# Expert FFN: down-projection PSUM layout, gate/up completion semaphores and Vector-engine ordering reworked

A Trainium2 kernel in raw Bass, reviewed for correctness before it was run.

## The reference

~~~python
import numpy as np
import jax
import jax.numpy as jnp
def _softmax(x, axis=-1):
    return jax.nn.softmax(x, axis=axis)
def _gelu(x):
    return jax.nn.gelu(x, approximate=True)
def _silu(x):
    return jax.nn.silu(x)
def _sigmoid(x):
    return jax.nn.sigmoid(x)
def _layernorm(x, axis=-1, eps=1e-05):
    m = jnp.mean(x, axis=axis, keepdims=True)
    v = jnp.var(x, axis=axis, keepdims=True)
    return (x - m) / jnp.sqrt(v + eps)
def _scatter_add(tgt, idx, src, axis=0):
    return tgt.at[idx].add(src)
def _segment_sum(src, seg, n):
    return jax.ops.segment_sum(src, seg, n)
kernel_name = 'mk_prb_d1_jaxref_r4_f51648'
def setup_inputs(seed: int=0):
    np.random.seed(seed)
    _w = jnp.asarray
    def _L0_attn_setup():
        import jax, jax.numpy as jnp
        import numpy as np
        D_MODEL = 256
        NHEAD = 16
        HEAD_DIM = D_MODEL // NHEAD
        LN_EPS = 1e-05
        ROPE_BASE = 10000.0
        def _rope_cos_sin(n, head_dim):
            inv_freq = 1.0 / ROPE_BASE ** (jnp.arange(0, head_dim, 2, dtype=jnp.float32) / head_dim)
            t = jnp.arange(n, dtype=jnp.float32)
            freqs = jnp.outer(t, inv_freq)
            return (jnp.cos(freqs), jnp.sin(freqs))
        def _apply_rope(x, cos, sin):
            B, H, N, hd = x.shape
            xr = x.reshape(B, H, N, hd // 2, 2)
            x0, x1 = (xr[..., 0], xr[..., 1])
            c = cos[None, None]
            s = sin[None, None]
            rot = jnp.stack([x0 * c - x1 * s, x0 * s + x1 * c], axis=-1)
            return rot.reshape(B, H, N, hd)
        key = jax.random.key(seed)
        ks = jax.random.split(key, 6)
        D = D_MODEL
        scale = 1.0 / np.sqrt(D)
        x = jax.random.normal(ks[0], (2, 512, D), dtype=jnp.float32)
        Wq = jax.random.normal(ks[1], (D, D), dtype=jnp.float32) * scale
        Wk = jax.random.normal(ks[2], (D, D), dtype=jnp.float32) * scale
        Wv = jax.random.normal(ks[3], (D, D), dtype=jnp.float32) * scale
        Wo = jax.random.normal(ks[4], (D, D), dtype=jnp.float32) * scale
        bq = jnp.zeros((D,), jnp.float32)
        bk = jnp.zeros((D,), jnp.float32)
        bv = jnp.zeros((D,), jnp.float32)
        bo = jnp.zeros((D,), jnp.float32)
        ln_w = jnp.ones((D,), jnp.float32)
        ln_b = jnp.zeros((D,), jnp.float32)
        return {'x': x, 'ln_w': ln_w, 'ln_b': ln_b, 'Wq': Wq, 'bq': bq, 'Wk': Wk, 'bk': bk, 'Wv': Wv, 'bv': bv, 'Wo': Wo, 'bo': bo}
    _L0_attn_in = _L0_attn_setup()
    def _L0_ffn_setup():
        import jax, jax.numpy as jnp
        import numpy as np
        B, S, D = (4, 1024, 256)
        E, I = (8, 512)
        CAPACITY = 2
        K = max(1, int(S / E * CAPACITY))
        key = jax.random.key(seed)
        k1, k2, k3, k4, k5 = jax.random.split(key, 5)
        x = jax.random.normal(k1, (B, S, D), dtype=jnp.float32)
        gate_w = jax.random.normal(k2, (D, E), dtype=jnp.float32) * 0.006
        Wg = jax.random.normal(k3, (E, D, I), dtype=jnp.float32) * 0.02
        Wu = jax.random.normal(k4, (E, D, I), dtype=jnp.float32) * 0.02
        Wd = jax.random.normal(k5, (E, I, D), dtype=jnp.float32) * 0.02
        return {'x': x, 'gate_w': gate_w, 'Wg': Wg, 'Wu': Wu, 'Wd': Wd}
    _L0_ffn_in = _L0_ffn_setup()
    _d = {'L0_attn_x': _L0_attn_in['x'], 'L0_attn_ln_w': _L0_attn_in['ln_w'], 'L0_attn_ln_b': _L0_attn_in['ln_b'], 'L0_attn_Wq': _L0_attn_in['Wq'], 'L0_attn_bq': _L0_attn_in['bq'], 'L0_attn_Wk': _L0_attn_in['Wk'], 'L0_attn_bk': _L0_attn_in['bk'], 'L0_attn_Wv': _L0_attn_in['Wv'], 'L0_attn_bv': _L0_attn_in['bv'], 'L0_attn_Wo': _L0_attn_in['Wo'], 'L0_attn_bo': _L0_attn_in['bo'], 'L0_ffn_gate_w': _L0_ffn_in['gate_w'], 'L0_ffn_Wg': _L0_ffn_in['Wg'], 'L0_ffn_Wu': _L0_ffn_in['Wu'], 'L0_ffn_Wd': _L0_ffn_in['Wd']}
    _x0 = _d['L0_attn_x']
    _d['L0_attn_x'] = jax.random.normal(jax.random.fold_in(jax.random.key(seed), 1), (8, 1024, 256), dtype=_x0.dtype)
    del _x0
    return _d
def reference(L0_attn_x, L0_attn_ln_w, L0_attn_ln_b, L0_attn_Wq, L0_attn_bq, L0_attn_Wk, L0_attn_bk, L0_attn_Wv, L0_attn_bv, L0_attn_Wo, L0_attn_bo, L0_ffn_gate_w, L0_ffn_Wg, L0_ffn_Wu, L0_ffn_Wd):
    def _L0_attn_ref(x, ln_w, ln_b, Wq, bq, Wk, bk, Wv, bv, Wo, bo):
        import jax, jax.numpy as jnp
        import numpy as np
        D_MODEL = 256
        NHEAD = 16
        HEAD_DIM = D_MODEL // NHEAD
        LN_EPS = 1e-05
        ROPE_BASE = 10000.0
        def _rope_cos_sin(n, head_dim):
            inv_freq = 1.0 / ROPE_BASE ** (jnp.arange(0, head_dim, 2, dtype=jnp.float32) / head_dim)
            t = jnp.arange(n, dtype=jnp.float32)
            freqs = jnp.outer(t, inv_freq)
            return (jnp.cos(freqs), jnp.sin(freqs))
        def _apply_rope(x, cos, sin):
            B, H, N, hd = x.shape
            xr = x.reshape(B, H, N, hd // 2, 2)
            x0, x1 = (xr[..., 0], xr[..., 1])
            c = cos[None, None]
            s = sin[None, None]
            rot = jnp.stack([x0 * c - x1 * s, x0 * s + x1 * c], axis=-1)
            return rot.reshape(B, H, N, hd)
        B, N, D = x.shape
        H, hd = (NHEAD, HEAD_DIM)
        mu = jnp.mean(x, axis=-1, keepdims=True)
        var = jnp.mean(jnp.square(x - mu), axis=-1, keepdims=True)
        xn = (x - mu) * jax.lax.rsqrt(var + LN_EPS) * ln_w + ln_b
        def proj(W, b):
            return (xn @ W.T + b).reshape(B, N, H, hd).transpose(0, 2, 1, 3)
        q = proj(Wq, bq)
        k = proj(Wk, bk)
        v = proj(Wv, bv)
        cos, sin = _rope_cos_sin(N, hd)
        q = _apply_rope(q, cos, sin)
        k = _apply_rope(k, cos, sin)
        scores = jnp.einsum('bhqd,bhkd->bhqk', q, k) / jnp.sqrt(jnp.float32(hd))
        attn = jax.nn.softmax(scores, axis=-1)
        out = jnp.einsum('bhqk,bhkd->bhqd', attn, v)
        out = out.transpose(0, 2, 1, 3).reshape(B, N, D)
        return x + out @ Wo.T + bo
    def _L0_ffn_ref(x, gate_w, Wg, Wu, Wd):
        import jax, jax.numpy as jnp
        import numpy as np
        B, S, D = (4, 1024, 256)
        E, I = (8, 512)
        CAPACITY = 2
        K = max(1, int(S / E * CAPACITY))
        logits = jnp.einsum('bsd,de->bse', x, gate_w)
        affinity = jax.nn.softmax(logits, axis=-1)
        affinity_T = jnp.transpose(affinity, (0, 2, 1))
        gating, index = jax.lax.top_k(affinity_T, K)
        b_idx = jnp.arange(x.shape[0])[:, None, None]
        x_sel = x[b_idx, index]
        g = jnp.einsum('bekd,edi->beki', x_sel, Wg)
        u = jnp.einsum('bekd,edi->beki', x_sel, Wu)
        h = jax.nn.silu(g) * u
        out = jnp.einsum('beki,eid->bekd', h, Wd)
        contrib = out * gating[..., None]
        x_out = jnp.zeros_like(x).at[b_idx, index].add(contrib)
        return x_out
    x = L0_attn_x
    xn = _layernorm(x, axis=-1)
    x = x + _L0_attn_ref(xn, L0_attn_ln_w, L0_attn_ln_b, L0_attn_Wq, L0_attn_bq, L0_attn_Wk, L0_attn_bk, L0_attn_Wv, L0_attn_bv, L0_attn_Wo, L0_attn_bo) + _L0_ffn_ref(xn, L0_ffn_gate_w, L0_ffn_Wg, L0_ffn_Wu, L0_ffn_Wd)
    return x
_drawn_inputs = setup_inputs
def setup_inputs(seed=0):
    import zlib
    import numpy as np
    out = dict(_drawn_inputs(seed))
    spreads = {'L0_attn_ln_w': (1.0, 0.6),
     'L0_attn_ln_b': (0.0, 0.43),
     'L0_attn_bq': (0.0, 0.8),
     'L0_attn_bk': (0.0, 0.8),
     'L0_attn_bv': (0.0, 0.537),
     'L0_attn_bo': (0.0, 0.538)}
    factors = {'L0_ffn_gate_w': 8.0, 'L0_ffn_Wg': 8.0, 'L0_ffn_Wu': 8.0, 'L0_ffn_Wd': 8.0}
    for name, (base, spread) in spreads.items():
        noise = np.random.default_rng([zlib.crc32(name.encode()), seed]).standard_normal(out[name].shape)
        drawn = base * np.exp(spread * noise) if base else spread * noise
        out[name] = jnp.asarray(drawn.astype(out[name].dtype))
    for name, factor in factors.items():
        out[name] = (out[name] * factor).astype(out[name].dtype)
    return out
~~~

## The kernel before

This version passed the check below.

Parts that the change does not touch are left out, as marked.

~~~python
from contextlib import ExitStack
import concourse.bass as bass
import numpy as np
from concourse import mybir
ACT = mybir.ActivationFunctionType
ALU = mybir.AluOpType
AX_X = mybir.AxisListType.X
F32 = mybir.dt.float32
F32R = mybir.dt.float32r
BF16 = mybir.dt.bfloat16
U32 = mybir.dt.uint32
P = 128
LN_EPS = 1e-5
NHEAD = 16
NEXPERT = 8
DMA = 16
HPG = 4
KEYS_W = 32
NPART = 3
RUNS = (3, 2, 1)
SCORE_LIMIT = 78.0
VALUE_LIMIT = 32.0
# ... lines 23 to 38 left out
def build(nc, x, ln_w, ln_b, wq_t, wk_t, wv_t, wo_t, bq, bk, bv, bo, gate_w, wg, wu, wd,
          cos, sin, ident, row0, heads, out):
    T, D = x.shape
    NB = 8
    S = T // NB
    TT = S // P
    DC = D // P
    HALF = S // 2
    HT = HALF // P
    HD = D // NHEAD
    HR = HD // 2
    NG = NHEAD // HPG
    KT = S // P
    STEPS = NG * 2 * KT
    ROWS = sum(RUNS) * HD
    SHIFT = ROWS
    FULL = ROWS + NPART
    SCALE = float(HD) ** -0.5
    E = NEXPERT
    CAP = 2 * S // E
    BE = NB * E
    F = wg.shape[2]
    FC = F // P
    q_dram = nc.dram_tensor("q_parts", (NB, NPART, 2, HR, NHEAD, S), BF16).ap()
    k_dram = nc.dram_tensor("k_parts", (NB, NPART, 2, HR, NHEAD, S), BF16).ap()
    shift_dram = nc.dram_tensor("shift_parts", (NB, NG, NPART, HPG * KT, P), BF16).ap()
    o_dram = nc.dram_tensor("o_sums", (NB, 2, NG, HPG, 2, HD, HALF), F32).ap()
    rec_dram = nc.dram_tensor("den_recs", (NB, 2, NHEAD, HALF), F32).ap()
    xn_dram = nc.dram_tensor("xn_rows", (T, D), F32).ap()
    outer = ExitStack()
    with outer:
        def sem(name):
            return outer.enter_context(nc.semaphore(name))
        def keep(name, shape, dt):
            return outer.enter_context(nc.sbuf_tensor(name, shape, dt))
# ... lines 74 to 82 left out
def attention_part(nc, ctx, g):
# ... lines 84 to 89 left out
    def sb(name, shape, dt=F32):
        return ctx.enter_context(nc.sbuf_tensor(name, shape, dt))
    def ps(name, shape):
        return ctx.enter_context(nc.psum_tensor(name, shape, F32))
    def sem(name):
        return ctx.enter_context(nc.semaphore(name))
    w_hi = [sb(f"w_hi{i}", [P, DC, D], F32R) for i in range(4)]
    w_lo = [sb(f"w_lo{i}", [P, DC, D], F32R) for i in range(4)]
    WQ, WK, WV, WO = range(4)
# ... lines 99 to 172 left out
    HPC = P // HD
    CONSTS = 12
    JOB = ((0, 1, 2, 3, 4, 5, 6, 7, 8, 11), (9, 10, 12, 13, 14, 15, 16, 17, 18, 22))
    VJOB = (19, 20, 21, 23)
    V_AFTER = {(1, 8): (0, 1, 2), (1, 9): (3,)}
    PJOB = 24
    JOBS = PJOB + 2
    HJOBS = len(JOB[0])
    LIMIT = (SCORE_LIMIT / SCALE) ** 2
    LIMIT_BITS = int(np.float32(LIMIT).view(np.int32))
    QUARTERS = S // (2 * P)
    PARTS_DMA = 2 * DMA
    STACK_DMA = 2 * len(RUNS) * DMA
    HALF_STEPS = (((5, 6), (7, 8), (9, 10), (11, 12), (13, 14),
# ... lines 187 to 189 left out
    V_STEPS = ((51, 51, 52), (52, 53, 53), (54, 54, 55), (57, 58, 58))
    PEAK_STEP = (60, 61)
    EXTRA_STEP = 54
    assert EXTRA_STEP % 3 == 0 and (STEPS - 1) % 3 == 0
    WO_STEPS = ((11, 12, 13), (14, 15, 16), (37, 38, 39), (40, 41, 42))
    NORM_STEP, ROUTER_STEP, AFFINITY_STEP = (2, 15), (15, 39), (18, 42)
    ROTARY_STEP, PARTS_STEP = ((21, 26), (45, 50)), ((25, 29), (46, 51))
    DEN_STEP, SPLIT_STEP = (3, 24), (9, 34)
    TOP_OPS = 3 * CAP // 8
    raw_weights = [probs[0][:, i, :].rearrange("p (c n) -> p c n", c=DC) for i in range(4)]
    def in_order():
        return sorted(((th, k) for th in range(2) for k in range(HJOBS)), key=lambda tk: JOB[tk[0]][tk[1]])
    def probs_of(s):
        return s % 3 if s < EXTRA_STEP else 1 if s == EXTRA_STEP else (s - EXTRA_STEP - 1) % 3
    def steps_since(s):
        return next(n for n in range(1, STEPS) if probs_of((s - n) % STEPS) == probs_of(s))
    def need(eng, s, value):
        if not isinstance(value, int) or value > 0:
            eng.wait_ge(s, value)
    def hold(eng, s, value):
        need(eng, s, value)
        if not isinstance(value, int):
            eng.sem_inc(passed, 1)
    def scores_wide(eng, b):
        hold(eng, bound_ready, b + 1)
        bits = bound[0:1, b:b + 1] if isinstance(b, int) else bound[0:1, bass.ds(b, 1)]
        return eng.value_load(bits.bitcast(mybir.dt.int32), min_val=0, max_val=2 ** 31 - 1) > LIMIT_BITS
    def passes_on(eng, *counts):
        for s, n in counts:
# ... lines 219 to 221 left out
    def _(sp):
# ... lines 223 to 300 left out
        def attend(b, nxt, prev):
# ... lines 302 to 304 left out
            shift_rows(b, 0, wide)
            if prev is not None:
                store_o(prev, 2 * NG - 1)
                load_sums(prev, 0)
# ... lines 309 to 314 left out
            store_o(b, 1)
            if prev is not None:
                load_sums(prev, 1)
                spread_rec(prev, 1)
            store_o(b, 2)
            if nxt is not None:
                store_parts(nxt, 0)
            hold(sp, exp_done[1], b * STEPS + 4 * KT)
# ... lines 323 to 325 left out
            store_o(b, 4)
            if prev is not None:
                store_y(prev)
                hold(sp, y_out, 2 * DMA * (prev + 1))
            hold(sp, exp_done[1], b * STEPS + 6 * KT)
            shift_rows(b, 3, wide)
            store_o(b, 5)
            if nxt is not None:
                store_parts(nxt, 1)
                first_stack(nxt)
# ... lines 336 to 352 left out
    def _(pool):
# ... lines 354 to 395 left out
        def attend(b, nxt, prev):
            if nxt is not None:
                load_x(nxt, 0)
            set_v(b, 1)
            if nxt is not None:
                deviations(nxt, 0)
            if prev is not None:
                divide(prev, 0)
            if nxt is not None:
                base_rows(nxt, 0)
                load_x(nxt, 1)
            set_v(b, 2)
            if nxt is not None:
                deviations(nxt, 1)
                squares(nxt, 0)
                base_rows(nxt, 1)
            if prev is not None:
                divide(prev, 1)
            set_v(b, 3)
            if nxt is not None:
                squares(nxt, 1)
                hold(pool, side_free, nxt * JOBS + PJOB)
# ... lines 418 to 437 left out
    @block.scalar
    def _(act):
        def router(n, th):
            act.wait_ge(side_free, n * JOBS + JOB[th][4] + 1)
            act.activation(lg_exp[:, :, :], lg[:, :, :], ACT.Exp).then_inc(lg_exped, 1)
        def attend(b, nxt, prev):
            for s in range(STEPS):
                at = b * STEPS + s
                for i in range(2):
                    act.wait_ge(qk_done[i], at + 1)
                    if i == 0:
                        need(act, pv_done, at - steps_since(s) + 1)
                    act.activation(probs[probs_of(s)][:, 2 * i:2 * i + 2, :], score[i][:, :, :], ACT.Exp,
                                   scale=SCALE).then_inc(exp_done[i], 1)
                if nxt is not None and s in ROUTER_STEP:
                    router(nxt, ROUTER_STEP.index(s))
        act.wait_ge(weights_in, 4 * DMA)
        for i in range(4):
            act.copy(w_hi[i][:, :, :], raw_weights[i]).then_inc(weights_high, 1)
        router(0, 0)
        router(0, 1)
        act.wait_ge(weights_split, 1)
        attend(0, 1, None)
        with act.Fori(1, NB - 1) as b:
            attend(b, b + 1, b - 1)
        attend(NB - 1, None, NB - 2)
    @block.tensor
    def _(pe):
        def open_side(n, job):
            need(pe, side_free, n * JOBS + job - 1)
            return side[job % 2]
        def half_job(n, th, k, piece):
            u, job = 2 * n + th, JOB[th][k]
            cols = slice(th * HALF, (th + 1) * HALF)
            bank = open_side(n, job) if piece == 0 else side[job % 2]
            if k < 4:
                src, ready, c = ((xn, xn_ready), (z, z_ready))[k // 2] + (k % 2,)
                pe.wait_ge(ready, u + 1)
                for t in range(piece * HT // 2, (piece + 1) * HT // 2):
                    last = pe.transpose(bank[:, t * P:(t + 1) * P], src[:, t, c * P:(c + 1) * P], ident_sb[:, :])
            elif k == 4:
                for t in range(piece * HT // 2, (piece + 1) * HT // 2):
                    for c in range(DC):
                        last = pe.matmul(bank[:, t * E:(t + 1) * E], xnT[:, c, t * P:(t + 1) * P],
                                         gate_sb[:, c, :], start=c == 0, stop=c == DC - 1)
            elif k == 9:
                pe.wait_ge(sq_ready, u + 1)
                for a in range(2):
                    last = pe.matmul(bank[piece * KEYS_W:(piece + 1) * KEYS_W, :], heads_bf[:, :],
                                     square[2 * piece + a][:, :], start=a == 0, stop=a == 1)
            else:
                w, a = ((WQ, 0), (WQ, 1), (WK, 0), (WK, 1))[k - 5]
                pe.wait_ge(zn_ready, u + 1)
                wt, zt = PASSES(w)[piece]
                for c in range(DC):
                    last = pe.matmul(bank[:, :], wt[:, c, a * P:(a + 1) * P], zt[:, c, cols],
                                     start=piece == 0 and c == 0, stop=piece == 2 and c == DC - 1)
            if piece == len(HALF_STEPS[th][k]) - 1:
                last.then_inc(side_full, 1)
        TILE_PASSES = (((0, 0), (0, 1)), ((0, 2), (1, 0)), ((1, 1), (1, 2)))
        def PASSES(w):
            return (w_hi[w], zn_hi), (w_lo[w], zn_hi), (w_hi[w], zn_lo)
        def v_job(n, pair, piece):
            job = VJOB[pair]
            bank = open_side(n, job) if piece == 0 else side[job % 2]
            pe.wait_ge(zn_ready, 2 * n + 2)
            for t2, i in TILE_PASSES[piece]:
                t, (wt, zt) = 2 * pair + t2, PASSES(WV)[i]
                for c in range(DC):
                    last = pe.matmul(bank[:, t2 * D:(t2 + 1) * D], zt[:, c, t * P:(t + 1) * P], wt[:, c, :],
                                     start=i == 0 and c == 0, stop=i == 2 and c == DC - 1)
            if piece == 2:
                last.then_inc(side_full, 1)
        def peak_job(n, i):
            bank = open_side(n, PJOB + i)
            if i == 0:
                pe.wait_ge(side_free, n * JOBS + PJOB)
            else:
                pe.wait_ge(v_peaked, n + 1)
            for c in range(2):
                last = pe.transpose(bank[0:1, c * P:(c + 1) * P], peaks[:, 2 * i + c:2 * i + c + 1], ident_sb[:, :])
            last.then_inc(side_full, 1)
        def wo_job(d, quarter, piece):
            pe.wait_ge(at_split, QUARTERS * d + quarter + 1)
            if piece == 0 and quarter > 0:
                pe.wait_ge(y_ready, QUARTERS * d + quarter)
            hi, lo = at_hi[quarter % 2], at_lo[quarter % 2]
            for t, i in TILE_PASSES[piece]:
                at, wt = ((hi, w_hi[WO]), (lo, w_hi[WO]), (hi, w_lo[WO]))[i]
                for c in range(DC):
                    last = pe.matmul(wo_ps[:, t, :], at[:, c, t * P:(t + 1) * P], wt[:, c, :],
                                     start=i == 0 and c == 0, stop=i == 2 and c == DC - 1)
            if piece == 2:
                last.then_inc(wo_done, 1)
        def maxima(b, hg, at):
            u, n = b * NG + hg, HPG * KT
            par = hg % 2
            for i in range(2):
                need(pe, exp_done[i], at)
            for k in range(n):
                j, t = k // KT, k % KT
# ... lines 539 to 547 left out
        def pv(s, done, g_half=None, group=None):
# ... lines 549 to 551 left out
            if kt == 0:
                need(pe, o_copied, g_half)
            if s % (2 * KT) == 0:
                pe.wait_ge(v_ones_ready, group + 1)
# ... lines 556 to 566 left out
        def attend(b, nxt, prev):
            wide = scores_wide(pe, b)
            for s in range(STEPS):
# ... lines 570 to 577 left out
                for i in range(2):
                    need(pe, exp_done[i], at)
                    for j in range(2):
                        last = pe.matmul(score[i][:, j, :], k_stack[par][0:FULL, 2 * i + j, kt * P:(kt + 1) * P],
                                         q_stack[par][0:FULL, 2 * i + j, qh * HALF:(qh + 1) * HALF],
                                         start=True, stop=True)
                    last.then_inc(qk_done[i], 1)
                    if i == 0 and s >= 2:
                        pv(s - 2, at - 1, b * 2 * NG + (s - 2) // KT, b * NG + (s - 2) // (2 * KT))
                    elif i == 0 and (not isinstance(b, int) or b > 0):
                        pv(s - 2 + STEPS, at - 1)
                if prev is not None:
                    for quarter in range(QUARTERS):
                        for piece, at_step in enumerate(WO_STEPS[quarter]):
                            if at_step == s:
                                wo_job(prev, quarter, piece)
                if nxt is not None:
                    for th in range(2):
                        for k in range(HJOBS):
# ... lines 597 to 631 left out
    def _(dve):
# ... lines 633 to 650 left out
        def norm2(n, th):
            u = 2 * n + th
            dve.wait_ge(rstd1_done, u + 1)
            need(dve, xn_out, DMA * u)
            scaled(xn, xin, mv1, rstd1, xn_ready)
            dve.wait_ge(xn_ready, u + 1)
# ... lines 657 to 661 left out
        def take(n, job):
            dve.wait_ge(side_full, n * JOBS + job + 1)
            return side[job % 2]
        def turned_x(n, th, c):
            job = JOB[th][c]
            bank = take(n, job)
            dve.tensor_copy(xnT[:, c, :], bank[:, :]).then_inc(side_free, 1)
        def turned_z(n, th, c):
            bank = take(n, JOB[th][2 + c])
            dve.tensor_scalar(znT[:, c, :], bank[:, :], lnw_sb[:, c:c + 1], lnb_sb[:, c:c + 1],
                              ALU.mult, ALU.add).then_inc(side_free, 1)
            if c == DC - 1:
# ... lines 674 to 680 left out
        def logits(n, th):
            bank = take(n, JOB[th][4])
            view = bank[:, 0:HT * E].rearrange("p (t e) -> p t e", e=E)
            dve_a.mark(dve.tensor_reduce(lg_max[:, :], view, AX_X, ALU.max))
            dve_a.settle(dve)
# ... lines 686 to 698 left out
        def biased(n, th, k):
            bank = take(n, JOB[th][5 + k])
            bias = (bq_sb, bk_sb)[k // 2]
            dve.tensor_scalar(qk[k][:, :], bank[:, :], bias[:, k % 2:k % 2 + 1], None, ALU.add)\
               .then_inc(side_free, 1)
        def rotary(n, th, s):
# ... lines 705 to 717 left out
        def norm_peaks(n, th):
            bank = take(n, JOB[th][9])
            dve.tensor_reduce(peaks[0:2 * KEYS_W, th:th + 1], bank[0:2 * KEYS_W, :], AX_X, ALU.max)\
               .then_inc(side_free, 1)
        def value_peaks(n):
# ... lines 723 to 726 left out
        def limits(n):
            dve_f.start(n)
            bank = take(n, PJOB)
            dve.tensor_reduce(norms[:, :], bank[0:1, 0:2 * P].rearrange("o (h c) -> o c h", h=2), AX_X, ALU.max)\
               .then_inc(side_free, 1)
            bank = take(n, PJOB + 1)
            dve.tensor_scalar(terms[:, KEYS_W:KEYS_W + P], bank[0:1, 0:P], LIMIT / VALUE_LIMIT, None, ALU.mult)
            dve.tensor_scalar(terms[:, KEYS_W + P:KEYS_W + 2 * P], bank[0:1, P:2 * P], -LIMIT / VALUE_LIMIT, None,
                              ALU.mult).then_inc(side_free, 1)
            dve.wait_ge(side_free, (n + 1) * JOBS)
# ... lines 737 to 745 left out
        def split(n, th, s):
            u = 2 * n + th
            if s == 0:
                need(dve, parts_out, u * PARTS_DMA)
                dve_a.settle(dve)
            else:
# ... lines 752 to 772 left out
        def values(n, pair):
            bank = take(n, VJOB[pair])
            if pair == 0:
                need(dve, v_ones_ready, NG * n)
            for t in range(2):
                last = dve.tensor_tensor(v_sb[:, 2 * pair + t, :], bank[:, t * D:(t + 1) * D], bv_sb[:, :], ALU.add)
            last.then_inc(side_free, 1)
        def half_job(n, th, k):
# ... lines 781 to 790 left out
        def copy_o(b, il):
            i = b * 2 * NG + il
            dve.wait_ge(pv_done, (i + 1) * KT)
            need(dve, o_out[il % 2], (b * NG + il // 2) * DMA)
            dve.tensor_copy(o_sb[il % 2][:, :], o_ps[:, :]).then_inc(o_copied, 1)
        def invert(d, qh):
# ... lines 797 to 815 left out
        def maxima(b, hg):
# ... lines 817 to 822 left out
            dve.wait_ge(max_turned, u + 1)
            need(dve, shift_out, DMA * u)
            dve_b.mark(dve.tensor_scalar(neg_max[:, :], score[0][0:n, 0, 0:P], -1.0, None, ALU.mult))
            dve_b.settle(dve)
# ... lines 827 to 851 left out
        def attend(b, nxt, prev):
            wide = scores_wide(dve, b)
            for s in range(STEPS):
# ... lines 855 to 859 left out
                if s % KT == 1:
                    if s > 1:
                        copy_o(b, s // KT - 1)
                    elif prev is not None:
                        copy_o(prev, 2 * NG - 1)
                if prev is not None:
                    if s in DEN_STEP:
                        invert(prev, DEN_STEP.index(s))
# ... lines 868 to 870 left out
                    for quarter in range(QUARTERS):
                        if WO_STEPS[quarter][-1] == s:
                            add_base(prev, quarter)
                if nxt is not None:
                    for th, at in enumerate(NORM_STEP):
                        if s == at:
# ... lines 877 to 921 left out
        for th, k in in_order():
# ... lines 923 to 929 left out
            if k == 5:
                affinities(0, th)
            if th == 0 and k in (4, 5, 7):
                (norm1, norm2, norm3)[(k - 3) // 2](0, 1)
        value_peaks(0)
# ... lines 935 to 943 left out
            for i in range(2):
                quarter_split(NB - 1, 2 * qh + i)
            for i in range(2):
                add_base(NB - 1, 2 * qh + i)
def expert_part(nc, ctx, g):
    (T, D, NB, S, DC, E, CAP, BE, F, FC) = (g[k] for k in "T D NB S DC E CAP BE F FC".split())
    out, xn_dram, wg, wu, wd = (g[k] for k in "out xn_dram wg wu wd".split())
    ident_sb, row0_sb, top_gate, top_row = (g[k] for k in "ident_sb row0_sb top_gate top_row".split())
    SLOTS = 4 * P
    ST = SLOTS // P
    HALVES = CAP // P
    UNITS = NB * HALVES // ST
    COLS = NB * HALVES
    def sb(name, shape, dt=F32):
        return ctx.enter_context(nc.sbuf_tensor(name, shape, dt))
    def ps(name, shape):
        return ctx.enter_context(nc.psum_tensor(name, shape, F32))
    def sem(name):
        return ctx.enter_context(nc.semaphore(name))
    row_f = sb("row_f", [BE, CAP])
    rows_all = sb("rows_all", [P, E, NB, HALVES], U32)
    gates_all = sb("gates_all", [P, E, NB, HALVES])
    rows_flat = rows_all[:, :, :, :].rearrange("p e b h -> p (e b h)")
    gates_flat = gates_all[:, :, :, :].rearrange("p e b h -> p (e b h)")
    rows_now = [sb(f"rows_now{i}", [P, ST], U32) for i in range(UNITS)]
    shapes = ([P, DC, F], [P, DC, F], [P, FC, D])
    w_raw = [sb(f"w_raw{i}", s) for i, s in enumerate(shapes)]
    w_hi = [[sb(f"we_hi{k}{i}", s, F32R) for i, s in enumerate(shapes)] for k in range(2)]
    w_lo = [[sb(f"we_lo{k}{i}", s, F32R) for i, s in enumerate(shapes)] for k in range(2)]
    GATE, UP, DOWN = range(3)
    WEIGHTS = len(shapes)
    xs = [sb(f"xs{i}", [P, ST, D]) for i in range(2)]
    x_hi, x_lo = sb("x_hi", [P, DC, SLOTS], F32R), sb("x_lo", [P, DC, SLOTS], F32R)
    silu = [sb(f"silu{i}", [P, SLOTS]) for i in range(2)]
    h = [sb(f"h{i}", [P, SLOTS]) for i in range(2)]
    h_hi, h_lo = sb("h_hi", [P, FC, SLOTS], F32R), sb("h_lo", [P, FC, SLOTS], F32R)
    y = [[sb(f"y{i}{t}", [P, D]) for t in range(ST)] for i in range(2)]
    g_ps = [ps(f"g_ps{i}", [P, SLOTS]) for i in range(2)]
    u_ps = [ps(f"u_ps{i}", [P, SLOTS]) for i in range(2)]
    xt_ps = [ps(f"xt_ps{i}", [P, SLOTS]) for i in range(DC)]
    d_ps = [ps(f"d_ps{i}", [P, SLOTS]) for i in range(2)]
    row_cast, row_added, top_turned, top_spread = (
        sem(n) for n in ("row_cast", "row_added", "top_turned", "top_spread"))
    w_in, w_high, w_split = sem("w_in"), sem("w_high"), sem("w_split")
    rows_set = sem("rows_set")
    gathered = [sem(f"gathered{i}") for i in range(2)]
    scattered = [sem(f"scattered{i}") for i in range(UNITS)]
    xt_full, x_high, x_split = sem("xt_full"), sem("x_high"), sem("x_split")
    gu_full, silu_done, h_done, h_high, h_split = (
        sem(n) for n in ("gu_full", "silu_done", "h_done", "h_high", "h_split"))
    down_full, y_scaled = sem("down_full"), sem("y_scaled")
    passed = sem("passed_e")
    def need(eng, s, value):
        if not isinstance(value, int) or value > 0:
            eng.wait_ge(s, value)
    def hold(eng, s, value):
        need(eng, s, value)
        if not isinstance(value, int):
            eng.sem_inc(passed, 1)
    def experts(eng, pair):
        pair(0, False)
        with eng.Fori(1, E // 2 - 1) as p:
            pair(p, False)
        pair(E // 2 - 1, True)
    block = ctx.enter_context(nc.Block())
    @block.sync
    def _(sp):
        def load(e):
            for raw, dram in zip(w_raw, (wg, wu, wd)):
                sp.dma_start(raw[:, :, :], dram[e].rearrange("(c p) n -> p c n", p=P)).then_inc(w_in, DMA)
        def pair(p, last):
            for k in range(2):
                if not (last and k == 1):
                    hold(sp, w_split, WEIGHTS * (2 * p + k + 1))
                    load(2 * p + k + 1)
        load(0)
        experts(sp, pair)
    @block.gpsimd
    def _(pool):
        def gather(e, bp, par):
            unit = UNITS * e + bp
            need(pool, scattered[bp], ST * DMA * e)
            hold(pool, xt_full, DC * (unit - 1))
            pool.tensor_copy(rows_now[bp][:, :], rows_flat[:, bass.ds(e * COLS + bp * ST, ST)]).then_inc(rows_set, 1)
            hold(pool, rows_set, unit + 1)
            for t in range(ST):
                pool.indirect_dma_start(xs[par][:, t, :], None, xn_dram[:, :],
                                        bass.IndirectOffsetOnAxis(ap=rows_now[bp][:, t:t + 1], axis=0))\
                    .then_inc(gathered[par], DMA)
        def scatter(e, bp, par):
            unit = UNITS * e + bp
            for t in range(ST):
                hold(pool, y_scaled, ST * unit + t + 1)
                pool.indirect_dma_start(out[:, :], bass.IndirectOffsetOnAxis(ap=rows_now[bp][:, t:t + 1], axis=0),
                                        y[par][t][:, :], None, compute_op=ALU.add)\
                    .then_inc(scattered[bp], DMA)
        def pair(p, last):
            for k in range(2):
                for bp in range(UNITS):
                    e, n = 2 * p + k, k * UNITS + bp
                    if not (last and n == 2 * UNITS - 1):
                        gather(e + (bp + 1) // UNITS, (bp + 1) % UNITS, (n + 1) % 2)
                    scatter(e, bp, n % 2)
        pool.wait_ge(top_spread, 2 * HALVES)
        gather(0, 0, 0)
        experts(pool, pair)
        for bp in range(UNITS):
            pool.wait_ge(scattered[bp], ST * DMA * E)
    @block.scalar
    def _(act):
        def split_w(e, k, m):
            act.wait_ge(w_in, 3 * DMA * (e + 1))
            act.copy(w_hi[k][m][:, :, :], w_raw[m][:, :, :]).then_inc(w_high, 1)
        def turned(unit):
            for c in range(DC):
                act.wait_ge(xt_full, DC * unit + c + 1)
                act.copy(x_hi[:, c, :], xt_ps[c][:, :]).then_inc(x_high, 1)
        def high(unit, f):
            act.wait_ge(h_done, FC * unit + f + 1)
            act.copy(h_hi[:, f, :], h[f % 2][:, :]).then_inc(h_high, 1)
        def pair(p, last):
            for k in range(2):
                for bp in range(UNITS):
                    unit = UNITS * (2 * p + k) + bp
                    for f in range(FC):
                        act.wait_ge(gu_full, FC * unit + f + 1)
                        act.activation(silu[f % 2][:, :], g_ps[f % 2][:, :], ACT.Silu).then_inc(silu_done, 1)
                        if f > 0:
                            high(unit, f - 1)
                    high(unit, FC - 1)
                    if not (last and k == 1 and bp == UNITS - 1):
                        turned(unit + 1)
                    if bp < WEIGHTS and not (last and k == 1):
                        split_w(2 * p + k + 1, 1 - k, bp)
        turned(0)
        for m in range(WEIGHTS):
            split_w(0, 0, m)
        experts(act, pair)
    @block.tensor
    def _(pe):
        def turn(unit, par):
            pe.wait_ge(gathered[par], ST * DMA * ((unit - par) // 2 + 1) if isinstance(unit, int)
                       else (unit - par) * (ST * DMA // 2) + ST * DMA)
            for c in range(DC):
                need(pe, x_split, DC * unit + c - 1)
                for t in range(ST):
                    last = pe.transpose(xt_ps[c][:, t * P:(t + 1) * P], xs[par][:, t, c * P:(c + 1) * P], ident_sb[:, :])
                last.then_inc(xt_full, 1)
        def gate_up(unit, k):
            pe.wait_ge(x_split, DC * unit + DC)
            for f in range(FC):
                need(pe, h_done, FC * unit + f - 1)
                for w, bank in ((GATE, g_ps), (UP, u_ps)):
                    for i, (wt, xt) in enumerate(((w_hi, x_hi), (w_lo, x_hi), (w_hi, x_lo))):
                        for c in range(DC):
                            last = pe.matmul(bank[f % 2][:, :], wt[k][w][:, c, f * P:(f + 1) * P], xt[:, c, :],
                                             start=i == 0 and c == 0, stop=i == 2 and c == DC - 1)
                last.then_inc(gu_full, 1)
        def down(unit, k):
            def part(t, fs):
                for f in fs:
                    pe.wait_ge(h_split, FC * unit + f + 1)
                    for i, (ht, wt) in enumerate(((h_hi, w_hi), (h_lo, w_hi), (h_hi, w_lo))):
                        last = pe.matmul(d_ps[t % 2][:, 0:D], ht[:, f, t * P:(t + 1) * P], wt[k][DOWN][:, f, :],
                                         start=i == 0 and f == 0, stop=i == 2 and f == FC - 1)
                return last
            for t in range(2):
                need(pe, y_scaled, ST * unit + t - 1)
                part(t, range(FC - 1))
            for t in range(2):
                part(t, (FC - 1,)).then_inc(down_full, 1)
            for t in range(2, ST):
                pe.wait_ge(y_scaled, ST * unit + t - 1)
                part(t, range(FC)).then_inc(down_full, 1)
        def pair(p, last):
            for k in range(2):
                for bp in range(UNITS):
                    e, n = 2 * p + k, k * UNITS + bp
                    unit = UNITS * e + bp
                    if bp == 0:
                        pe.wait_ge(w_split, WEIGHTS * (e + 1))
                    gate_up(unit, k)
                    if not (last and n == 2 * UNITS - 1):
                        turn(unit + 1, (n + 1) % 2)
                    down(unit, k)
        pe.wait_ge(row_added, 1)
        for i, src in enumerate((row_f, top_gate)):
            for half in range(HALVES):
                last = pe.transpose(d_ps[i][:, half * BE:(half + 1) * BE], src[:, half * P:(half + 1) * P],
                                    ident_sb[0:BE, 0:BE])
        last.then_inc(top_turned, 1)
        turn(0, 0)
        experts(pe, pair)
    @block.vector
    def _(dve):
        def split_w(e, k, m):
            dve.wait_ge(w_high, WEIGHTS * e + m + 1)
            dve.tensor_tensor(w_lo[k][m][:, :, :], w_raw[m][:, :, :], w_hi[k][m][:, :, :], ALU.subtract)\
               .then_inc(w_split, 1)
        def turned(unit):
            for c in range(DC):
                dve.wait_ge(x_high, DC * unit + c + 1)
                dve.tensor_tensor(x_lo[:, c, :], xt_ps[c][:, :], x_hi[:, c, :], ALU.subtract).then_inc(x_split, 1)
        def low(unit, f):
            dve.wait_ge(h_high, FC * unit + f + 1)
            dve.tensor_tensor(h_lo[:, f, :], h[f % 2][:, :], h_hi[:, f, :], ALU.subtract).then_inc(h_split, 1)
        def pair(p, last):
            for k in range(2):
                for bp in range(UNITS):
                    e, n = 2 * p + k, k * UNITS + bp
                    unit = UNITS * e + bp
                    for f in range(FC):
                        dve.wait_ge(silu_done, FC * unit + f + 1)
                        need(dve, h_split, FC * unit + f - 1)
                        dve.tensor_tensor(h[f % 2][:, :], u_ps[f % 2][:, :], silu[f % 2][:, :], ALU.mult)\
                           .then_inc(h_done, 1)
                        if f > 0:
                            low(unit, f - 1)
                    low(unit, FC - 1)
                    if not (last and n == 2 * UNITS - 1):
                        turned(unit + 1)
                    if bp < WEIGHTS and not (last and k == 1):
                        split_w(e + 1, 1 - k, bp)
                    need(dve, scattered[(bp - 2) % UNITS], ST * DMA * (e + (bp >= 2)))
                    for t in range(ST):
                        dve.wait_ge(down_full, ST * unit + t + 1)
                        dve.tensor_scalar(y[n % 2][t][:, :], d_ps[t % 2][:, 0:D],
                                          gates_flat[:, bass.ds(e * COLS + bp * ST + t, 1)], None, ALU.mult)\
                           .then_inc(y_scaled, 1)
        dve.tensor_copy(row_f[:, :], top_row[:, :]).then_inc(row_cast, 1)
        dve.wait_ge(row_cast, 1)
        dve.tensor_scalar(row_f[:, :], row_f[:, :], row0_sb[:, :], None, ALU.add).then_inc(row_added, 1)
        dve.wait_ge(top_turned, 1)
        for i, to in enumerate((rows_all, gates_all)):
            for half in range(HALVES):
                dve.tensor_copy(to[:, :, :, half], d_ps[i][:, half * BE:(half + 1) * BE]
                                .rearrange("p (b e) -> p e b", e=E)).then_inc(top_spread, 1)
        dve.wait_ge(top_spread, 2 * HALVES)
        turned(0)
        for m in range(WEIGHTS):
            split_w(0, 0, m)
        experts(dve, pair)
def kernel(**inputs):
    import numpy as np
    import concourse.bacc as bacc
    from concourse.bass_utils import run_bass_kernel_spmd as run
    x = np.ascontiguousarray(inputs["L0_attn_x"])
    NB, S, D = x.shape
    HD = D // NHEAD
    order = np.arange(D).reshape(NHEAD, HD // 2, 2).transpose(2, 1, 0).reshape(D)
    inv_freq = np.float32(1.0) / np.float32(10000.0) ** (np.arange(0, HD, 2, dtype=np.float32) / np.float32(HD))
    angle = np.outer(np.arange(S, dtype=np.float32), inv_freq).astype(np.float32)
    def columns(v):
        return v.reshape(-1, P).T
    arrays = {
        "x": x.reshape(NB * S, D),
        "ln_w": columns(inputs["L0_attn_ln_w"]), "ln_b": columns(inputs["L0_attn_ln_b"]),
        "wq_t": inputs["L0_attn_Wq"].T[:, order], "wk_t": inputs["L0_attn_Wk"].T[:, order],
        "wv_t": inputs["L0_attn_Wv"].T, "wo_t": inputs["L0_attn_Wo"].T,
        "bq": columns(inputs["L0_attn_bq"][order]), "bk": columns(inputs["L0_attn_bk"][order]),
        "bv": inputs["L0_attn_bv"], "bo": inputs["L0_attn_bo"],
        "gate_w": inputs["L0_ffn_gate_w"],
        "wg": inputs["L0_ffn_Wg"], "wu": inputs["L0_ffn_Wu"], "wd": inputs["L0_ffn_Wd"],
        "cos": np.repeat(np.cos(angle).T, NHEAD, axis=0), "sin": np.repeat(np.sin(angle).T, NHEAD, axis=0),
        "ident": np.eye(P, dtype=np.float32),
        "heads": (np.arange(P)[:, None] % NHEAD == np.arange(KEYS_W)[None, :]).astype(np.float32),
        "row0": np.repeat(np.arange(NB, dtype=np.float32) * S, NEXPERT)[:, None],
    }
    arrays = {k: np.ascontiguousarray(v) for k, v in arrays.items()}
    nc = bacc.Bacc("TRN2", target_bir_lowering=False, num_devices=1)
    args = {k: nc.dram_tensor(f"in_{k}", v.shape, mybir.dt.from_np(v.dtype), kind="ExternalInput").ap()
            for k, v in arrays.items()}
    out = nc.dram_tensor("out_0", (NB * S, D), F32, kind="ExternalOutput").ap()
    build(nc, **args, out=out)
    r = run(nc, [{f"in_{k}": v for k, v in arrays.items()}], core_ids=[0])
    return r.results[0]["out_0"].reshape(NB, S, D)
~~~

## The change

The change aims to shorten stalls in the expert loop. Each of the four 128-row tiles of the down projection gets its own half of a `d_ps` bank, so TensorE no longer waits for VectorE to scale tiles 0 and 1 before it starts tiles 2 and 3. The gate and up results are announced by separate semaphores, so ScalarE can begin SiLU while the up matmuls still run. VectorE scales the finished rows before it splits the next expert's weights.

~~~diff
--- before.py
+++ after.py
@@ -981,17 +981,19 @@
     g_ps = [ps(f"g_ps{i}", [P, SLOTS]) for i in range(2)]
     u_ps = [ps(f"u_ps{i}", [P, SLOTS]) for i in range(2)]
     xt_ps = [ps(f"xt_ps{i}", [P, SLOTS]) for i in range(DC)]
     d_ps = [ps(f"d_ps{i}", [P, SLOTS]) for i in range(2)]
+    def rows_ps(t):
+        return d_ps[t % 2][:, t // 2 * D:(t // 2 + 1) * D]
     row_cast, row_added, top_turned, top_spread = (
         sem(n) for n in ("row_cast", "row_added", "top_turned", "top_spread"))
     w_in, w_high, w_split = sem("w_in"), sem("w_high"), sem("w_split")
     rows_set = sem("rows_set")
     gathered = [sem(f"gathered{i}") for i in range(2)]
     scattered = [sem(f"scattered{i}") for i in range(UNITS)]
     xt_full, x_high, x_split = sem("xt_full"), sem("x_high"), sem("x_split")
-    gu_full, silu_done, h_done, h_high, h_split = (
-        sem(n) for n in ("gu_full", "silu_done", "h_done", "h_high", "h_split"))
+    gate_full, up_full, silu_done, h_done, h_high, h_split = (
+        sem(n) for n in ("gate_full", "up_full", "silu_done", "h_done", "h_high", "h_split"))
     down_full, y_scaled = sem("down_full"), sem("y_scaled")
     passed = sem("passed_e")
     def need(eng, s, value):
         if not isinstance(value, int) or value > 0:
@@ -1065,9 +1067,9 @@
             for k in range(2):
                 for bp in range(UNITS):
                     unit = UNITS * (2 * p + k) + bp
                     for f in range(FC):
-                        act.wait_ge(gu_full, FC * unit + f + 1)
+                        act.wait_ge(gate_full, FC * unit + f + 1)
                         act.activation(silu[f % 2][:, :], g_ps[f % 2][:, :], ACT.Silu).then_inc(silu_done, 1)
                         if f > 0:
                             high(unit, f - 1)
                     high(unit, FC - 1)
@@ -1092,29 +1094,29 @@
         def gate_up(unit, k):
             pe.wait_ge(x_split, DC * unit + DC)
             for f in range(FC):
                 need(pe, h_done, FC * unit + f - 1)
-                for w, bank in ((GATE, g_ps), (UP, u_ps)):
+                for w, bank, full in ((GATE, g_ps, gate_full), (UP, u_ps, up_full)):
                     for i, (wt, xt) in enumerate(((w_hi, x_hi), (w_lo, x_hi), (w_hi, x_lo))):
                         for c in range(DC):
                             last = pe.matmul(bank[f % 2][:, :], wt[k][w][:, c, f * P:(f + 1) * P], xt[:, c, :],
                                              start=i == 0 and c == 0, stop=i == 2 and c == DC - 1)
-                last.then_inc(gu_full, 1)
+                    last.then_inc(full, 1)
         def down(unit, k):
             def part(t, fs):
                 for f in fs:
                     pe.wait_ge(h_split, FC * unit + f + 1)
                     for i, (ht, wt) in enumerate(((h_hi, w_hi), (h_lo, w_hi), (h_hi, w_lo))):
-                        last = pe.matmul(d_ps[t % 2][:, 0:D], ht[:, f, t * P:(t + 1) * P], wt[k][DOWN][:, f, :],
+                        last = pe.matmul(rows_ps(t), ht[:, f, t * P:(t + 1) * P], wt[k][DOWN][:, f, :],
                                          start=i == 0 and f == 0, stop=i == 2 and f == FC - 1)
                 return last
             for t in range(2):
-                need(pe, y_scaled, ST * unit + t - 1)
+                need(pe, y_scaled, ST * (unit - 1) + t + 1)
                 part(t, range(FC - 1))
             for t in range(2):
                 part(t, (FC - 1,)).then_inc(down_full, 1)
             for t in range(2, ST):
-                pe.wait_ge(y_scaled, ST * unit + t - 1)
+                need(pe, y_scaled, ST * (unit - 1) + t + 1)
                 part(t, range(FC)).then_inc(down_full, 1)
         def pair(p, last):
             for k in range(2):
                 for bp in range(UNITS):
@@ -1153,24 +1155,25 @@
                     e, n = 2 * p + k, k * UNITS + bp
                     unit = UNITS * e + bp
                     for f in range(FC):
                         dve.wait_ge(silu_done, FC * unit + f + 1)
+                        dve.wait_ge(up_full, FC * unit + f + 1)
                         need(dve, h_split, FC * unit + f - 1)
                         dve.tensor_tensor(h[f % 2][:, :], u_ps[f % 2][:, :], silu[f % 2][:, :], ALU.mult)\
                            .then_inc(h_done, 1)
                         if f > 0:
                             low(unit, f - 1)
                     low(unit, FC - 1)
                     if not (last and n == 2 * UNITS - 1):
                         turned(unit + 1)
-                    if bp < WEIGHTS and not (last and k == 1):
-                        split_w(e + 1, 1 - k, bp)
                     need(dve, scattered[(bp - 2) % UNITS], ST * DMA * (e + (bp >= 2)))
                     for t in range(ST):
                         dve.wait_ge(down_full, ST * unit + t + 1)
-                        dve.tensor_scalar(y[n % 2][t][:, :], d_ps[t % 2][:, 0:D],
+                        dve.tensor_scalar(y[n % 2][t][:, :], rows_ps(t),
                                           gates_flat[:, bass.ds(e * COLS + bp * ST + t, 1)], None, ALU.mult)\
                            .then_inc(y_scaled, 1)
+                    if bp < WEIGHTS and not (last and k == 1):
+                        split_w(e + 1, 1 - k, bp)
         dve.tensor_copy(row_f[:, :], top_row[:, :]).then_inc(row_cast, 1)
         dve.wait_ge(row_cast, 1)
         dve.tensor_scalar(row_f[:, :], row_f[:, :], row0_sb[:, :], None, ALU.add).then_inc(row_added, 1)
         dve.wait_ge(top_turned, 1)
~~~

## The check

The check is the build for the chip, then a run in the instruction-level simulator with its race detector on. The run must end, and the outputs must be finite and agree with the reference within bounds. The ways it can end:

A. it passes
B. a data race: two accesses to the same memory (SBUF, PSUM or DRAM) that nothing orders, a PSUM bank conflict among them
C. a semaphore race: a wait that different increments can meet, or an increment or clear that is not ordered with a wait and can change what the wait sees
D. deadlock or hang: instructions wait on each other for ever, whether the build finds the cycle, the simulator stops, or the run times out
E. NaN or inf turns up in an output or on the way
F. wrong values: finite, but they differ from the reference by more than the check allows
G. a read of memory that was never written or still holds another tile's data, or an access out of bounds
H. the build refuses the kernel: no space, an operand or instruction that the hardware rules do not allow, or a check of the builder such as low-precision accumulation
I. the chip stops the program with an error

## The review, before the run

The sizes are D=256, SLOTS=512, FC=4, ST=4, UNITS=4, DC=2 and E=8. `g_ps`, `u_ps`, `xt_ps` and `d_ps` are two tensors each of 512 fp32 columns, so all eight PSUM banks are taken and each tensor is exactly one bank.

**Down projection, the riskiest place.** `rows_ps(t)` puts t=0 in `d_ps[0][:, 0:256]`, t=2 in `d_ps[0][:, 256:512]`, and t=1 and t=3 likewise in `d_ps[1]`. The byte ranges are disjoint, but t and t+2 share a bank on all four quadrants.

The old wait for t=2 was `ST * unit + t - 1` = 4·unit+1, meaning VectorE had finished reading t=0 of this unit. The new wait is `ST * (unit - 1) + t + 1` = 4·unit−1, which is t=2 of the previous unit. For unit 0 it is −1 and is skipped.

Trace one unit. PE finishes `part(0, (FC - 1,))` and increments `down_full`. It issues the three matmuls of `part(1, (FC - 1,))`, then goes straight to t=2, a `start=True` write into bank `d_ps[0]`. After `down_full` reaches 4·unit+1, VectorE runs `tensor_scalar(y..., rows_ps(0), ...)`, which reads the same bank.

Nothing orders that read against the t=2 matmuls. The remaining waits in `part` are on `h_split`, already satisfied. VectorE can start later still, because it may first stall on `scattered`. t=1 and t=3 have the same hole in `d_ps[1]`.

The Trainium skill's PSUM page says a TensorE write and a VectorE read of one bank and quadrant collide even at disjoint columns, and that ordering must be by bank. Every bank visible in the previous version was handed over whole, `side`, `wo_ps` and the old `d_ps` among them.

**Next unit's t=0 and t=1.** The explicit wait covers only the same half-bank. `h_split` for the unit is incremented by VectorE after all four scalings of unit−1 in program order, so this direction is closed.

**Written bits.** The t=2 start clears the bank's bits, but t=0's group has already ended and the data stays. Groups t=0 and t=1, which are interleaved, lie in different banks. The attention part's `v_job` already runs two groups one after the other in a bank. Sums are safe.

**Gate/up split.**
- `g_ps` and `u_ps` reuse: PE waits `h_done >= FC*unit+f-1` before the gate matmuls, so h of f−2 has consumed both banks.
- `silu[f % 2]` reuse: `gate_full` for f follows that same wait, so the f−2 reader is done.
- `u_ps` read: guarded by the new `dve.wait_ge(up_full, FC * unit + f + 1)`.
- `x_hi` overwritten by `turned(unit+1)`: ScalarE first passes `high(unit, FC-1)`, which waits for the last `h_done`. That follows the last `up_full`, so all up matmuls have finished reading.
- `x_lo`: VectorE has waited on `up_full` itself.
- `h_hi` and `h_lo`: they are written after `gate_full` of this unit, hence after `down(unit-1)`.

**Counts.** `gate_full` and `up_full` each rise by 4 per unit, to 128 in total, with one producer and matching waits. `y_scaled` and `down_full` still rise by 4 per unit.

**Moved `split_w`.** `w_high` comes from ScalarE, which needs only `w_in`. That load was released by the current expert's earlier `w_split`. PE needs the three splits only at bp=0 of the next expert, and they are issued at bp=0, 1 and 2. There is no cycle. `w_lo[1-k]` was last read by expert e−1, whose `down` precedes this unit's `up_full`.

**`y` and scatter.** The `scattered` wait before scaling is unchanged.

**Start-up.** The transposes into `d_ps` are read before `turned(0)`, which gates `gate_up(0)`, so `down(0)` comes after them.

**Shapes.** Columns 256:512 of fp32 end at 2 KiB, so no output crosses a bank.

The least trusted line is `need(pe, y_scaled, ST * (unit - 1) + t + 1)` for t=2 and 3. The remaining doubt is whether the race detector works at bank granularity. By bytes alone the change is ordered.

A 0.23, B 0.68, C 0.02, D 0.02, E 0.01, F 0.01, G 0.01, H 0.01, I 0.01

Forecast: B

## The result

The version failed with a data race.

~~~text
PsumBankConflict: PSUM bank conflict (core 0): DVE READ(d_ps0) and the earlier PE WRITE(d_ps0) both use PSUM bank 6, partitions 0-31, and nothing orders them: the earlier instruction is PE instruction #5840 and engine DVE is only synchronized with PE instructions through #5825. Two engines may not access one 2048-byte PSUM bank within the same 32-partition quadrant at the same time, reads included and whether or not their bytes overlap (here partitions 0-127 on PE and 0-127 on DVE): the bank is one single-ported RAM per partition and the hardware does not arbitrate. On trn2 the NEFF runs to completion and NRT reports TRAINIUM_NC_ERROR_TYPE_PSUM_COLLISION (NRT_EXEC_COMPLETED_WITH_ERR, code 1004), a colliding read can return corrupted data and a colliding Activation or DVE write is mostly dropped; measured for every pairing of a PE write, an Activation read or write and a DVE read or write in one block, clean across quadrants and across banks. Order the two with a semaphore wait, or put them on different banks. (neuron-cc's scheduler fences such pairs, in a pass concourse does not run; Tile serializes the accesses to each PSUM bank.)
Prior Instruction I-11879 :  PE Matmult out=[dt.float32@d_ps0_set+256:[[512, 128], [1, 256]]] in=[dt.float32r@we_lo02_set+768:[[1024, 128], [1, 256]], dt.float32r@h_hi_set+1792:[[2048, 128], [1, 128]]] start_tensor_calc=False stop_tensor_calc=True tile_size=(128, 128) tile_position=(0, 0)  update:S[down_full]++1
Current Instruction I-15207 : DVE TensorScalarPtr wait:S[down_full]>=1 out=[dt.float32@y00_set:[[256, 128], [1, 256]]] in=[dt.float32@d_ps0_set:[[512, 128], [1, 256]], dt.float32@gates_all_set:[[128, 128], [1, 1]]] op0=AluOpType.mult reverse0=False op1=AluOpType.bypass reverse1=False apply_transpose=False is_tensor_scalar_addr=False is_scalar_tensor_tensor=False is_tensor_tensor_scan=False negate_second_output=False  update:S[y_scaled]++1
~~~

## The repair

A later version passed the same check. Against the failing version:

~~~diff
--- before.py
+++ after.py
@@ -977,19 +977,19 @@
     silu = [sb(f"silu{i}", [P, SLOTS]) for i in range(2)]
     h = [sb(f"h{i}", [P, SLOTS]) for i in range(2)]
     h_hi, h_lo = sb("h_hi", [P, FC, SLOTS], F32R), sb("h_lo", [P, FC, SLOTS], F32R)
     y = [[sb(f"y{i}{t}", [P, D]) for t in range(ST)] for i in range(2)]
     g_ps = [ps(f"g_ps{i}", [P, SLOTS]) for i in range(2)]
     u_ps = [ps(f"u_ps{i}", [P, SLOTS]) for i in range(2)]
     xt_ps = [ps(f"xt_ps{i}", [P, SLOTS]) for i in range(DC)]
     d_ps = [ps(f"d_ps{i}", [P, SLOTS]) for i in range(2)]
     def rows_ps(t):
-        return d_ps[t % 2][:, t // 2 * D:(t // 2 + 1) * D]
+        return (d_ps[0], d_ps[1], g_ps[(FC - 1) % 2], u_ps[(FC - 1) % 2])[t][:, 0:D]
     row_cast, row_added, top_turned, top_spread = (
         sem(n) for n in ("row_cast", "row_added", "top_turned", "top_spread"))
     w_in, w_high, w_split = sem("w_in"), sem("w_high"), sem("w_split")
     rows_set = sem("rows_set")
     gathered = [sem(f"gathered{i}") for i in range(2)]
     scattered = [sem(f"scattered{i}") for i in range(UNITS)]
     xt_full, x_high, x_split = sem("xt_full"), sem("x_high"), sem("x_split")
     gate_full, up_full, silu_done, h_done, h_high, h_split = (
         sem(n) for n in ("gate_full", "up_full", "silu_done", "h_done", "h_high", "h_split"))
@@ -1089,18 +1089,20 @@
             for c in range(DC):
                 need(pe, x_split, DC * unit + c - 1)
                 for t in range(ST):
                     last = pe.transpose(xt_ps[c][:, t * P:(t + 1) * P], xs[par][:, t, c * P:(c + 1) * P], ident_sb[:, :])
                 last.then_inc(xt_full, 1)
         def gate_up(unit, k):
             pe.wait_ge(x_split, DC * unit + DC)
             for f in range(FC):
                 need(pe, h_done, FC * unit + f - 1)
+                if f == (FC - 1) % 2:
+                    need(pe, y_scaled, ST * unit)
                 for w, bank, full in ((GATE, g_ps, gate_full), (UP, u_ps, up_full)):
                     for i, (wt, xt) in enumerate(((w_hi, x_hi), (w_lo, x_hi), (w_hi, x_lo))):
                         for c in range(DC):
                             last = pe.matmul(bank[f % 2][:, :], wt[k][w][:, c, f * P:(f + 1) * P], xt[:, c, :],
                                              start=i == 0 and c == 0, stop=i == 2 and c == DC - 1)
                     last.then_inc(full, 1)
         def down(unit, k):
             def part(t, fs):
                 for f in fs:
@@ -1109,19 +1111,18 @@
                         last = pe.matmul(rows_ps(t), ht[:, f, t * P:(t + 1) * P], wt[k][DOWN][:, f, :],
                                          start=i == 0 and f == 0, stop=i == 2 and f == FC - 1)
                 return last
             for t in range(2):
                 need(pe, y_scaled, ST * (unit - 1) + t + 1)
                 part(t, range(FC - 1))
             for t in range(2):
                 part(t, (FC - 1,)).then_inc(down_full, 1)
             for t in range(2, ST):
-                need(pe, y_scaled, ST * (unit - 1) + t + 1)
                 part(t, range(FC)).then_inc(down_full, 1)
         def pair(p, last):
             for k in range(2):
                 for bp in range(UNITS):
                     e, n = 2 * p + k, k * UNITS + bp
                     unit = UNITS * e + bp
                     if bp == 0:
                         pe.wait_ge(w_split, WEIGHTS * (e + 1))
                     gate_up(unit, k)
~~~

## Which parts matter

Each of these was run through the same check:

- only the part of the repair at lines 986 to 986 (from `return d_ps[t % 2][:, t // 2 * D:(t // 2 + 1) * D]`) of the failing version: failed with a data race ("PsumBankConflict: PSUM bank conflict (core 0): PE WRITE(g_ps1) and the earlier DVE READ(g_ps1) both use PSUM bank 1, partitions 0-31, and nothing orders them: the earlier instruction is DVE instruction #1573 and engine PE is only synchronized with DVE instructions through #1570. Two engines may not access one 2048-byte PSUM bank within the same 32-partition quadrant at the same time, reads included and whether or not their bytes overlap (here partitions 0-127 on DVE and 0-127 on PE): the bank is one single-ported RAM per partition and the hardware does n")
- only the part of the repair at lines 1098 to 1098 (from `for w, bank, full in ((GATE, g_ps, gate_full), (UP, u_ps, up_full)):`) of the failing version: failed with a data race, as before
- only the part of the repair at lines 1118 to 1118 (from `need(pe, y_scaled, ST * (unit - 1) + t + 1)`) of the failing version: failed with a data race, as before
- the repair without its part at lines 986 to 986 (from `return d_ps[t % 2][:, t // 2 * D:(t // 2 + 1) * D]`) of the failing version: failed with a data race, as before
- the repair without its part at lines 1098 to 1098 (from `for w, bank, full in ((GATE, g_ps, gate_full), (UP, u_ps, up_full)):`) of the failing version: failed with a data race ("PsumBankConflict: PSUM bank conflict (core 0): PE WRITE(g_ps1) and the earlier DVE READ(g_ps1) both use PSUM bank 1, partitions 0-31, and nothing orders them: the earlier instruction is DVE instruction #1573 and engine PE is only synchronized with DVE instructions through #1570. Two engines may not access one 2048-byte PSUM bank within the same 32-partition quadrant at the same time, reads included and whether or not their bytes overlap (here partitions 0-127 on DVE and 0-127 on PE): the bank is one single-ported RAM per partition and the hardware does n")
- the repair without its part at lines 1118 to 1118 (from `need(pe, y_scaled, ST * (unit - 1) + t + 1)`) of the failing version: passed the check

## Why

**The fault.** Two edits combine. `return d_ps[t % 2][:, t // 2 * D:(t // 2 + 1) * D]` puts tiles t and t+2 in disjoint halves of one bank. `need(pe, y_scaled, ST * (unit - 1) + t + 1)` in the third loop of `down` then replaces `pe.wait_ge(y_scaled, ST * unit + t - 1)`. The old wait held tile 2 until VectorE had scaled tile 0 of the same unit. The new one looks only at the previous unit, and for unit 0, t=2 it is −1 and is skipped. The byte ranges are ordered; the shared bank is not.

**Reading the message.** The VectorE instruction waits `S[down_full]>=1`, writes `y00` and reads `d_ps0` at offset 0. That is unit 0, t=0. The PE matmul writes `d_ps0_set+256` and reads `h_hi_set+1792`, which is 3·512 + 2·128, so f=3 and t=2. Its other operand is `we_lo02`, and it increments `down_full`. It is therefore the last matmul of tile 2.

VectorE knows PE through #5825. Counting matmuls only, three for t=1 at f=3 and twelve for t=2 lead from there to #5840. This fits #5825 being the matmul whose `down_full` increment released the read. After that increment PE meets only `h_split` waits that `part(0, (FC - 1,))` has already satisfied. Nothing makes PE wait for the read, or the read wait for tile 2.

The pair t=1 and t=3 in `d_ps[1]` has the same structure, but the message shows one conflict alone.

**The repair.** Two parts are needed together.

- The new `rows_ps` gives tiles 2 and 3 the banks `g_ps[(FC - 1) % 2]` and `u_ps[(FC - 1) % 2]`, which are `g_ps[1]` and `u_ps[1]`. They are free by then: PE has passed `h_split >= FC * unit + FC`, which follows SiLU's read of the gate bank and VectorE's read of the up bank for f=3. Each tile of a unit now has its own bank, so PE still runs ahead of the scaling.
- `need(pe, y_scaled, ST * unit)` at `f == (FC - 1) % 2` keeps the next unit's gate and up matmuls out of those banks until all four tiles are scaled. It stands at f=1, so f=0 can still overlap the scaling.

The runs confirm that both are needed. With `rows_ps` alone, or with the repair minus the new wait, the conflict moves to `g_ps1`: a PE write after a VectorE read. There PE knows VectorE through #1570 and the read is #1573. That fits the last `x_split` of `turned(1)` followed by the scalings of t=0, 1 and 2. With the wait alone, or without the new `rows_ps`, the check fails as before.

Deleting the `y_scaled` wait in the third loop is optional. The repair passes with that wait kept, and the deletion alone fails as before. The new wait makes it redundant: `ST * unit` is at least `ST * (unit - 1) + t + 1` for every t up to 3.

This is a cure: the banks differ, and the reuse of the borrowed banks is ordered by semaphores in both directions, by `h_split` before tiles 2 and 3 and by `y_scaled` after them.

The split of `gu_full` into `gate_full` and `up_full`, and the later `split_w`, have nothing to do with the fault. The repair leaves both in place and passes.

A smaller repair, not run, would keep the half-bank layout and restore `pe.wait_ge(y_scaled, ST * unit + t - 1)` for t=2 and 3, at the cost of the wait the change set out to remove.

**Not settled.** The runs do not show how long the two accesses overlap, or whether any value came out wrong.

## On a chip

Yes, if the read and the matmuls meet in time: the Trainium skill's PSUM page reports, measured on trn2, that a TensorE write and a VectorE read of one bank and quadrant raise `PSUM_COLLISION` (status 1004) even at disjoint columns, and that the read mostly returns wrong data. In the code, the `down_full` increment that releases the read of tile 0 is followed by only three further matmuls before tile 2, so an overlap is possible. How likely it is depends on when VectorE reaches the read, and no chip run is shown.

## The review in hindsight

The review was right, and it named the lines, the read of tile 0 and the tile 2 matmuls, the last of which is the write that the tool reported. The deciding step was to put numbers into both waits. The old one, 4·unit+1, meant that tile 0 of this unit had been read. The new one, 4·unit−1, reaches only into the previous unit and is skipped at unit 0. It also stated that "t and t+2 share a bank on all four quadrants" and looked for any other ordering, finding only `h_split` waits already satisfied.

It also closed the reverse direction, next unit's tiles 0 and 1, through `h_split` and VectorE's program order, which kept the fault confined to tiles 2 and 3. Its clearing of the gate/up split and of the moved `split_w` agrees with the repair, which keeps both and passes.

The stated doubt, "whether the race detector works at bank granularity", is answered by the message: it counts reads and disjoint bytes alike. No real flaw is left.

## What to carry to other kernels

When a change packs two results into disjoint columns of one PSUM bank and loosens a wait to match, redo the ordering per bank and quadrant: a read of one half still needs a semaphore against a write of the other half by another engine. Put unit 0 and one general unit into the old and the new wait value and name the access that each one covers. When a result moves into a bank borrowed from another stage, check the order against that stage's earlier accesses to the bank, and also order the next writer of that bank: here the new banks without the new `y_scaled` wait only moved the conflict to `g_ps1`.
